# A change to a kernel

A Trainium2 kernel in raw Bass. Each change is traced through the code before it is run; then its result is given, and at the end why.

## The inputs

From the reference program:

~~~python
kernel_name = 'mk_macaron_d1_jaxref_r4_8f3172'
~~~

The reference program's inputs, by name, type and shape:

~~~text
L0_attn_x: float32 [2, 1024, 512]
L0_attn_w_qkv: float32 [1536, 512]
L0_attn_w_out: float32 [512, 512]
L0_attn_b_out: float32 [512]
L0_ffn_gate_up_proj: float32 [8, 704, 512]
L0_ffn_down_proj: float32 [8, 512, 352]
L0_ffn_router_w: float32 [8, 512]
~~~

## The kernel

This version passes the check below. Parts that the changes do not touch are left out, as marked.

~~~python
from contextlib import ExitStack, contextmanager
import concourse.bass as bass
from concourse import mybir
ALU = mybir.AluOpType
ACT = mybir.ActivationFunctionType
AX = mybir.AxisListType
F32 = mybir.dt.float32
F32R = mybir.dt.float32r
P = 128
BANK = 512
class Count:
    def __init__(self, seq, per_seq, credit=0):
        self.base, self.per_seq, self.n = seq * per_seq + credit, per_seq, 0
    def next(self, k=1):
        self.n += k
        return self.base + self.n
    def now(self):
        return self.base + self.n
    def ago(self, k):
        return self.base + (self.n - k)
@contextmanager
def looped(i, times, per_turn):
    before = [(c, c.base, c.n) for c in per_turn]
# ... lines 24 to 29 left out
def macaron_block(nc, x, w_gu, w_dn, w_router, w_qk, w_v, w_out, b_out, expert_rows, key_blocks, out):
    D = x.shape[1]
    KC = D // P
    SEQS = 2
    TOK = x.shape[0] // SEQS
    TT = TOK // P
    HALVES = TOK // BANK
    TPH = TT // HALVES
    NE = w_router.shape[2]
    PAIRS = w_dn.shape[0]
    TILES = 2 * PAIRS
    HEADS, DH = 16, 32
    HG = P // DH
    GROUPS = HEADS // HG
    STACK = 3 * DH
    SCALE = float(DH) ** -0.5
    EPS = 1e-5
# ... lines 47 to 53 stand in the diff
    GU = 2 * TILES * HALVES
    DN = 2 * PAIRS * TT + TT
    ST = GROUPS * HALVES * TT * 2
    STEPS = GROUPS * HALVES * TT
    STEP_LINKS = 3 * (7 + TT) + 2 * 9 + GROUPS * 2 * HALVES + HEADS * 2 + GROUPS * HALVES * 2 + 2
    assert AUX % 2 == 0 and DN % 2 == 0
    with ExitStack() as ctx:
        def sb(where, name, shape, dt=F32):
            return where.enter_context(nc.sbuf_tensor(name, shape, dt))
        def sem(name):
            return ctx.enter_context(nc.semaphore(name))
        x_sb = sb(ctx, "x_sb", [P, TT, D])
        hT_hi = sb(ctx, "hT_hi", [P, KC, TOK], F32R)
        hT_lo = sb(ctx, "hT_lo", [P, KC, TOK], F32R)
        ident = sb(ctx, "ident", [P, P])
        router_raw = sb(ctx, "router_raw", [P, KC, NE])
        router = sb(ctx, "router", [P, KC, 2 * NE], F32R)
        stats = sb(ctx, "stats", [P, TT, 6])
        moments = sb(ctx, "moments", [P, 5, TT])
        ln = sb(ctx, "ln", [P, 6, TT])
        block_rows = sb(ctx, "block_rows", [P, TT, P], F32R)
        head_rows = sb(ctx, "head_rows", [P, P], F32R)
        in_head = sb(ctx, "in_head", [P, HG, 1])
# ... lines 77 to 82 stand in the diff
            dn_lo = sb(moe, "dn_lo", [P, 4, D], F32R)
            silu = sb(moe, "silu", [P, 2, BANK])
            scaled = sb(moe, "scaled", [P, 2, BANK])
            acts = sb(moe, "acts", [P, 2, BANK])
            gu_raw = sb(moe, "gu_raw", [P, 2, 2 * KC * P])
            gu_hi = sb(moe, "gu_hi", [P, 2, 2 * KC * P], F32R)
            gu_lo = sb(moe, "gu_lo", [P, 2, 2 * KC * P], F32R)
            h_sb = sb(moe, "h_sb", [P, 2, D])
# ... lines 91 to 93 left out
            sel_all = sb(moe, "sel_all", [2 * NE, TILES, P])
            sel = sb(moe, "sel", [2 * NE, 2, P], F32R)
            logits_lo = sb(moe, "logits_lo", [P, TT, NE])
            logits = sb(moe, "logits", [P, TT, NE])
            top = sb(moe, "top", [P, TT, 1])
            shifted = sb(moe, "shifted", [P, TT, NE])
            expd = sb(moe, "expd", [P, TT, NE])
            beats = sb(moe, "beats", [P, NE, TT, NE])
            rank = sb(moe, "rank", [P, TT, NE])
            picked = sb(moe, "picked", [P, TT, NE])
            total = sb(moe, "total", [P, TT, 1])
# ... lines 105 to 111 stand in the diff
                qst.append(sb(att, f"qst{slot}", [P, HG, TOK], F32R))
                kst.append(sb(att, f"kst{slot}", [P, HG, TOK], F32R))
            probsT = sb(att, "probsT", [P, 2, HG, BANK])
            block_out = sb(att, "block_out", [P, TT, BANK])
            v_sb = sb(att, "v_sb", [P, TT, D])
# ... lines 117 to 135 left out
            w_hi = sb(att, "w_hi", [P, BANK], F32R)
            w_lo = sb(att, "w_lo", [P, BANK], F32R)
            term = sb(att, "term", [P, 2, BANK])
            acc = sb(att, "acc", [P, BANK])
# ... lines 140 to 146 stand in the diff
        head_in = [sem(f"head_in{h}") for h in range(HG)]
# ... lines 148 to 153 stand in the diff
        attn_w_hi, qk_w_hi = sem("attn_w_hi"), sem("qk_w_hi")
        probs_ready = sem("probs_ready")
        v_drained = sem("v_drained")
        ones_in_stack, beta_ready = sem("ones_in_stack"), sem("beta_ready")
        beta_zero = sem("beta_zero")
        out_copied = sem("out_copied")
        dve_step = sem("dve_step")
        var_ready, ln_ready, shifted_ready = sem("var_ready"), sem("ln_ready"), sem("shifted_ready")
        combine_ready, router_ready = sem("combine_ready"), sem("router_ready")
        aux_drained = sem("aux_drained")
        acts_done = sem("acts_done")
        act_hi_done, act_ready = sem("act_hi_done"), sem("act_ready")
        gu_lo_done, dn_lo_done = sem("gu_lo_done"), sem("dn_lo_done")
        attn_w_lo, qk_w_lo = sem("attn_w_lo"), sem("qk_w_lo")
        dn_drained = sem("dn_drained")
        below_ready, max_ready = sem("below_ready"), sem("max_ready")
        inv_ready = sem("inv_ready")
        sums_drained = sem("sums_drained")
        w_ready, outT_ready = sem("w_ready"), sem("outT_ready")
        aux_full, gate_full, up_full, dn_full = sem("aux_full"), sem("gate_full"), sem("up_full"), sem("dn_full")
        scores_full, out_full, v_full = sem("scores_full"), sem("out_full"), sem("v_full")
        probs_used = sem("probs_used")
        x_rows = x.rearrange("(s t p) d -> s p t d", s=SEQS, p=P)
# ... lines 177 to 183 stand in the diff
        FIRST_STEP = 3
        def queue_bank(k):
            if MOE_AUX + TT <= k < MOE_AUX + TT + ATT_AUX:
                return gu_ps[:, 2 + k % 4, :] if k % 4 < 2 else aux_ps[:, k % 4 - 2, :]
# ... lines 188 to 197 left out
        def attention_steps():
            steps = [[[], [], []] for _ in range(STEPS + 1)]
            for g in range(GROUPS):
                at = g * HALVES * TT
# ... lines 202 to 235 left out
        STACKED = GROUPS - 1
        HEAD_DMAS = 16 * 3 * 2
        def first_slot(part, lo, n):
            return (part * 2 + lo) * HALVES + n
# ... lines 240 to 255 stand in the diff
                            for s in range(2):
                                sp.wait_ge(gu_hi_done, hi_c.next())
                                sp.wait_ge(gu_lo_done, lo_c.next())
                                sp.dma_start(gu_raw[:, s, :], w_gu[i * 2 + s]).then_inc(gu_in[s], 16)
# ... lines 260 to 268 stand in the diff
                sp.dma_start(gu_raw[:].rearrange("p a d -> p (a d)"), w_v).then_inc(attn_w_in, 16)
                before_units = drained_c.next(MOE_AUX + TT)
                for g in range(GROUPS):
                    if g == 0:
                        sp.wait_ge(aux_drained, before_units)
                        sp.dma_start(first_out[:, 0, :], b_out.partition_broadcast(P)).then_inc(bias_in, 16)
                    else:
                        sp.wait_ge(aux_drained, before_units + (NUMBER[("proj", g - 1) + PROJ[-1]] + 1))
                    sp.dma_start(qk_raw[:].rearrange("p a c f -> p (a c f)"), w_qk[g]).then_inc(qk_w_in, 16)
                    if g == 1:
                        for h in range(HG):
                            for part in range(2):
                                for r in range(3):
                                    at = first_slot(part, r == 2 - part, 0)
# ... lines 283 to 285 left out
                    for k, (part, n) in enumerate(PROJ if g else []):
                        sp.wait_ge(aux_drained, before_units + (NUMBER[("proj", g, part, n)] + 1))
                        for r in range(3):
                            src = qkT_lo if r == 2 - part else qkT_hi
                            for h in range(HG):
                                sp.dma_start((kst if part else qst)[g % 2][r * DH:(r + 1) * DH, h, n * BANK:(n + 1) * BANK].bitcast(F32),
                                             src[h * DH:(h + 1) * DH, k % 2, :].bitcast(F32)).then_inc(stack_in[k], 16)
                sp.dma_start(wo_raw[:].rearrange("p c d -> p (c d)"), w_out).then_inc(attn_w_in, 16)
# ... lines 294 to 304 stand in the diff
            nc.gpsimd.memset(one_col[:], 0.0).then_inc(ident_zero, 1)
            pool.wait_ge(ident_zero, 2)
# ... lines 307 to 312 stand in the diff
                pool.wait_ge(bias_in, seq * 16 + 16)
                pool.wait_ge(aux_drained, drained_c.now())
                for t in range(TT):
                    nc.gpsimd.tensor_tensor(x_sb[:, t, :], x_sb[:, t, :], first_out[:, 0, :], ALU.add).then_inc(bias_added, 1)
                first = drained_c.now()
                for half in range(GROUPS * HALVES):
                    last = half == GROUPS * HALVES - 1
                    for j in range(1, TT):
                        pool.wait_ge(aux_drained, first + (NUMBER[("block", half, j)] + 1))
                        if half or j > 1:
                            pool.wait_ge(terms_added, seq * (GROUPS * HALVES * (TT - 1)) + (half * (TT - 1) + j - 1))
                        nc.gpsimd.tensor_tensor(acc[:], acc[:], term[:, j % 2, :], ALU.add).then_inc(terms_added, 1)
                    if not last:
                        pool.wait_ge(terms_added, seq * (GROUPS * HALVES * (TT - 1)) + (half + 1) * (TT - 1))
                        pool.wait_ge(inv_ready, seq * (GROUPS * HALVES - 1) + (half + 1))
                        if half == 0:
# ... lines 329 to 334 stand in the diff
            act.sem_inc(silu_ready, 2)
            act.sem_inc(gu_hi_done, 2)
            act.sem_inc(dn_hi_done, 1)
            act.sem_inc(probs_ready, 1)
            act.sem_inc(v_drained, 2)
            act.sem_inc(out_copied, 1)
            with act.Fori(0, SEQS) as seq:
                var_c, ln_c = Count(seq, 3), Count(seq, 3)
                full_c = Count(seq, AUX)
                drained_c = Count(seq, AUX, 2)
                shifted_c = Count(seq, 2)
                gin_c = [Count(seq, 2 * PAIRS), Count(seq, 2 * PAIRS)]
# ... lines 347 to 375 stand in the diff
                            act.wait_ge(acts_done, freed_c.next())
                            nc.scalar.activation(silu[:, n, :], gu_ps[:, n, :], ACT.Silu).then_inc(silu_ready, 1)
# ... lines 378 to 389 stand in the diff
                    pair(1, True, first=True)
                    per = {gin_c[0]: 2, gin_c[1]: 2, din_c: 2, gate_c: 4 * HALVES, up_c: 4 * HALVES,
                           freed_c: 4 * HALVES, dn_c: 2 * TT}
                    with act.Fori(0, LOOP_PAIRS) as i:
                        with looped(i, LOOP_PAIRS, per):
                            for k in range(2):
                                dn_c.next(TT)
                                pair(i * 2 + 2 + k, True, s0=2 * k)
                    dn_c.next(TT)
                    pair(PAIRS - 1, False)
                    act.wait_ge(up_full, up_c.now())
                    if split_v:
# ... lines 402 to 410 stand in the diff
                        nc.scalar.activation(kst[slot][STACK:STACK + 2 * TT, h, :].rearrange("r (j k) -> r j k", k=P),
                                             key_rows[STACK:STACK + 2 * TT, :].unsqueeze(2).to_broadcast([2 * TT, TT, P]),
                                             ACT.Copy).then_inc(ones_in_stack, 1)
                def split_qk(g):
                    act.wait_ge(qk_w_in, qin_c.next() * 16)
                    nc.scalar.activation(qk_hi[:], qk_raw[:], ACT.Copy).then_inc(qk_w_hi, 1)
                split_qk(0)
                act.wait_ge(aux_drained, drained_c.now())
# ... lines 419 to 441 left out
                for step, places in enumerate(attention_steps()):
# ... lines 443 to 459 left out
                    if step == WO_STEP:
                        act.wait_ge(attn_w_in, seq * 32 + 32)
                        for quarter in stack_in:
                            act.wait_ge(quarter, (seq + 1) * (STACKED * UNIT_DMAS))
# ... lines 464 to 470 stand in the diff
            v = nc.vector
            dve.sem_inc(aux_drained, 2)
            dve.sem_inc(acts_done, 2)
            dve.sem_inc(gu_lo_done, 2)
            dve.sem_inc(dn_lo_done, 1)
            dve.sem_inc(dn_drained, 2)
            dve.sem_inc(sums_drained, 1)
            dve.wait_ge(consts_done, 2)
            for j in range(TT):
                ins = v.tensor_copy(block_rows[:, j, :].rearrange("p (h d) -> p h d", d=DH),
# ... lines 481 to 491 left out
            with dve.Fori(0, SEQS) as seq:
                step_c = Count(seq, STEP_LINKS)
                full_c, drained_c = Count(seq, AUX), Count(seq, AUX, 2)
                std_c, exp_c = Count(seq, 3), Count(seq, 2)
                silu_c, up_c = Count(seq, GU, 2), Count(seq, GU)
                acts_c, act_hi_c = Count(seq, GU, 2), Count(seq, GU)
                ghi_c, dhi_c = Count(seq, 2 * TILES, 2), Count(seq, 2 * PAIRS, 1)
                dn_c = Count(seq, DN)
                qhi_c = Count(seq, GROUPS)
                def link(ins):
                    ins.then_inc(dve_step, 1)
                    dve.wait_ge(dve_step, step_c.next())
                def aux_unit():
                    bank = queue_bank(full_c.n)
# ... lines 506 to 515 stand in the diff
                    v.tensor_scalar(moments[:, 3, :], moments[:, 2, :], 1.0 / D, EPS, ALU.mult, ALU.add)
# ... lines 517 to 522 stand in the diff
                    link(v.scalar_tensor_tensor(out=ln[:, 3, :], in0=ln[:, 3, :], scalar=-0.5, in1=ln[:, 0, :],
                                                op0=ALU.mult, op1=ALU.mult))
                    link(v.scalar_tensor_tensor(out=ln[:, 4, :], in0=ln[:, 3, :], scalar=1.5, in1=ln[:, 2, :],
                                                op0=ALU.add, op1=ALU.mult))
                    v.scalar_tensor_tensor(out=ln[:, 5, :], in0=moments[:, 0, :], scalar=-0.5, in1=ln[:, 4, :],
                                           op0=ALU.mult, op1=ALU.mult).then_inc(ln_ready, 1)
                    for t in range(TT):
                        cols = slice(t * P, (t + 1) * P)
                        ps = aux_unit().rearrange("p (c q) -> p c q", c=KC)
# ... lines 532 to 537 stand in the diff
                    v.tensor_tensor(logits[:], ps[:, :, 0:NE], logits_lo[:], ALU.add).then_inc(aux_drained, 1)
                    dve.wait_ge(aux_drained, drained_c.now())
                    link(v.tensor_reduce(top[:], logits[:], AX.X, ALU.max))
                    v.tensor_tensor(shifted[:], logits[:], top[:].to_broadcast([P, TT, NE]),
                                    ALU.subtract).then_inc(shifted_ready, 1)
                    for e in range(NE):
                        for cols, op in ((slice(0, e + 1), ALU.is_gt), (slice(e + 1, NE), ALU.is_ge)):
                            k = cols.stop - cols.start
                            if k:
                                ins = v.tensor_tensor(beats[:, e, :, cols], logits[:, :, e:e + 1].to_broadcast([P, TT, k]),
# ... lines 548 to 562 left out
                def split_gu(s):
                    dve.wait_ge(gu_hi_done, ghi_c.next())
                    v.tensor_tensor(gu_lo[:, s, :], gu_raw[:, s, :], gu_hi[:, s, :].bitcast(F32),
                                    ALU.subtract).then_inc(gu_lo_done, 1)
                def evacuate(s0, split_next):
# ... lines 568 to 570 left out
                    for s in range(2):
                        for n in range(HALVES):
                            cols = slice(n * BANK, (n + 1) * BANK)
# ... lines 574 to 576 left out
                            dve.wait_ge(up_full, up_c.next())
                            dve.wait_ge(aux_drained, drained_c.now())
                            v.tensor_tensor(acts[:, n, :], scaled[:, n, :], gu_ps[:, 2 + n, :],
                                            ALU.mult).then_inc(acts_done, 1)
                            dve.wait_ge(acts_done, acts_c.next())
                            v.tensor_copy(act_hi[:, s0 + s, cols], acts[:, n, :]).then_inc(act_hi_done, 1)
                            dve.wait_ge(act_hi_done, act_hi_c.next())
                            v.tensor_tensor(act_lo[:, s0 + s, cols], acts[:, n, :],
# ... lines 585 to 604 stand in the diff
                        with looped(i, LOOP_PAIRS, per):
                            evacuate(0, True)
                            add_down()
                            evacuate(2, True)
# ... lines 609 to 620 stand in the diff
                    dve.wait_ge(qk_w_hi, qhi_c.next())
                    v.tensor_tensor(qk_lo[:], qk_raw[:], qk_hi[:].bitcast(F32), ALU.subtract).then_inc(qk_w_lo, 1)
                split_qk()
                def proj_unit(g, part, n):
                    k = PROJ.index((part, n))
                    if g:
                        hi, lo = qkT_hi[:, k % 2, :], qkT_lo[:, k % 2, :]
                    else:
                        hi, lo = block_out[:, first_slot(part, 0, n), :].bitcast(F32R), block_out[:, first_slot(part, 1, n), :]
# ... lines 630 to 656 left out
                def weights(half):
                    n = half % HALVES
                    dve.wait_ge(probs_used, seq * STEPS + (2 + (half + 1) * TT))
                    if half:
                        dve.wait_ge(terms_added, seq * (GROUPS * HALVES * (TT - 1)) + (half * (TT - 1) - 1))
                    v.tensor_tensor(term[:, 0, :], dn_ps[:, 1, :], betaT[:, n * BANK:(n + 1) * BANK],
                                    ALU.mult).then_inc(sums_drained, 1)
                    dve.wait_ge(sums_drained, seq * (GROUPS * HALVES) + (half + 2))
                    link(v.tensor_copy(w_hi[:], term[:, 0, :]))
                    v.tensor_tensor(w_lo[:], term[:, 0, :], w_hi[:].bitcast(F32), ALU.subtract).then_inc(w_ready, 1)
# ... lines 667 to 680 left out
                def split_out(src, half):
                    g, n = divmod(half, HALVES)
                    cols = slice(n * BANK, (n + 1) * BANK)
# ... lines 684 to 706 left out
                for step, places in enumerate(attention_steps()):
# ... lines 708 to 719 left out
                    for place in range(3):
                        for u in places[place]:
# ... lines 722 to 725 left out
                            elif u[0] == "beta":
                                v.tensor_copy(betaT[:, u[2] * BANK:(u[2] + 1) * BANK], aux_unit()).then_inc(aux_drained, 1)
                            else:
                                finish_unit(u)
                        if place == 1 and step and step % TT == 0:
                            weights(step // TT - 1)
# ... lines 732 to 737 stand in the diff
                    if t == 2:
                        finish(GROUPS * HALVES - 1)
# ... lines 740 to 746 stand in the diff
        @block.tensor
        def _(pe):
            def product(ps, lhs, rhs, last=None):
                parts = [(c, a, b) for a, b in ((0, 0), (0, 1), (1, 0)) for c in range(KC)]
                for n, (c, a, b) in enumerate(parts):
                    mm = pe.matmul(ps, lhs(c, a), rhs(c, b), start=n == 0, stop=n == len(parts) - 1)
                return mm
            pe.sem_inc(probs_used, 2)
            pe.wait_ge(consts_done, 2)
            pe.wait_ge(router_ready, 5)
            with pe.Fori(0, SEQS) as seq:
                h_c = Count(seq, 3 * TT)
                aux_c = Count(seq, AUX)
                gate_c, up_c = Count(seq, GU), Count(seq, GU)
                ghi_c, glo_c = Count(seq, 2 * TILES, 2), Count(seq, 2 * TILES, 2)
                dhi_c, dlo_c = Count(seq, 2 * PAIRS, 1), Count(seq, 2 * PAIRS, 1)
                act_c = Count(seq, GU)
                dn_c = Count(seq, DN)
# ... lines 765 to 768 left out
                def aux_bank():
                    k = aux_c.n
                    aux_c.next()
                    pe.wait_ge(aux_drained, aux_c.ago(2) if MOE_AUX + TT <= k < MOE_AUX + TT + ATT_AUX else aux_c.now())
                    return queue_bank(k)
                def drained(unit):
# ... lines 775 to 805 stand in the diff
                    pe.wait_ge(dn_lo_done, dlo_c.next())
                    for t in range(TT):
                        cols = slice(t * P, (t + 1) * P)
                        at = dn_c.n % 2
                        pe.wait_ge(dn_drained, dn_c.next())
                        parts = [(s, a, b) for a, b in ((0, 0), (0, 1), (1, 0)) for s in (s0, s0 + 1)]
                        for n, (s, a, b) in enumerate(parts):
# ... lines 813 to 843 stand in the diff
                    pe.wait_ge(combine_ready, cw_c.next())
                    for n in range(HALVES):
                        ps = aux_bank()
                        for q in range(TPH):
                            mm = pe.transpose(ps[0:2 * NE, q * P:(q + 1) * P],
                                              combine_s[:, n * TPH + q, :].bitcast(F32), ident[:])
# ... lines 850 to 856 stand in the diff
                def w512(c, lo):
                    w = (gu_lo if lo else gu_hi)[:].rearrange("p a (b d) -> p (a b) d", d=D)
                    return w[:, c, :]
                pe.wait_ge(silu_ready, gate_c.now() + 2)
                def v_tile(t):
                    pe.wait_ge(v_drained, seq * TT + (t + 1))
                    product(gu_ps[:, t % 2, :], lambda c, lo: hT(lo, c, slice(t * P, (t + 1) * P)), w512).then_inc(v_full, 1)
# ... lines 864 to 870 left out
                def a_unit(g, u):
                    if u[0] == "scores":
# ... lines 873 to 879 left out
                        mm = pe.matmul(ps, qst[g % 2][0:STACK, h, qt * P:(qt + 1) * P],
                                       kst[g % 2][0:STACK, h, kh * BANK:(kh + 1) * BANK], start=True, stop=True)
                    else:
# ... lines 883 to 886 left out
                        for c in range(TPH):
                            mm = pe.transpose(ps[0:2 * TT, c * P:(c + 1) * P],
                                              neg_max_s[:, n * TPH + c, :, :].rearrange("p j b -> p (j b)").bitcast(F32), ident[:])
                    mm.then_inc(aux_full, 1)
                def beta_unit(g, n):
# ... lines 892 to 894 left out
                    for c in range(TPH):
                        mm = pe.transpose(ps[:, c * P:(c + 1) * P],
# ... lines 897 to 907 left out
                def probs_v(step):
# ... lines 909 to 913 left out
                    for h in range(HG):
                        mm = pe.matmul(dn_ps[h * DH:(h + 1) * DH, 0, :], v_sb[:, kt, g * P + h * DH:g * P + (h + 1) * DH],
                                       probsT[:, step % 2, h, :], start=True, stop=True, tile_position=(0, h * DH))
                    mm.then_inc(out_full, 1)
                def roinv_sums(step):
# ... lines 919 to 921 left out
                    for h in range(HG):
                        mm = pe.matmul(dn_ps[h * DH:(h + 1) * DH, 1, :], one_col[:, DH - 1 - kt:2 * DH - 1 - kt],
# ... lines 924 to 978 left out
def kernel(L0_attn_x, L0_attn_w_qkv, L0_attn_w_out, L0_attn_b_out, L0_ffn_gate_up_proj, L0_ffn_down_proj,
# ... lines 980 to 986 left out
    D = shape[-1]
    KC = D // P
    E, H2, _ = L0_ffn_gate_up_proj.shape
    H = H2 // 2
    TILES = E * H // P
# ... lines 992 to 995 left out
    router = own(np.asarray(L0_ffn_router_w).T.reshape(KC, P, E).transpose(1, 0, 2))
# ... lines 997 to 1002 left out
    expert_rows = np.tile(np.equal(np.arange(E)[:, None], rows[None, :]), (2, 1)).astype(np.float32)
# ... lines 1004 to 1014 left out
~~~

## The check

Each version is built for the chip and then run in the instruction-level simulator with its race detector on. The run must end, and the outputs must be finite and agree with the reference within bounds. A version can fail by a data race, a semaphore race, a deadlock, NaN or inf, wrong values, a read of memory that it has not written, or a refusal by the build. The simulator fills memory that was never written with NaN and refuses most reads of bytes that still belong to an earlier tile.

## Change 1, to the kernel above

~~~diff
--- before.py
+++ after.py
@@ -47,7 +47,7 @@
     LOOP_PAIRS = (PAIRS - 3) // 2
     assert TILES * P == expert_rows.shape[1] and PAIRS == 3 + 2 * LOOP_PAIRS and HALVES == 2
     A_UNITS = HG * (TT * HALVES + HALVES)
-    MOE_AUX = TT + 1 + HALVES + TILES * HALVES
+    MOE_AUX = TT + HALVES + 1 + HALVES + TILES * HALVES
     FINISH = GROUPS * HALVES * (1 + TT)
     ATT_AUX = GROUPS * (2 * HALVES + A_UNITS + HALVES) + FINISH
     AUX = 2 * MOE_AUX + TT + ATT_AUX
@@ -77,6 +77,7 @@
         one_col = sb(ctx, "one_col", [P, 2 * DH - 1])
         key_rows = sb(ctx, "key_rows", [P, TT])
         inv_sum = sb(ctx, "inv_sum", [P, BANK])
+        table_out = sb(ctx, "table_out", [P, 1])
         with ExitStack() as moe:
             dn_raw = sb(moe, "dn_raw", [P, 2, D])
             dn_hi = sb(moe, "dn_hi", [P, 4, D], F32R)
@@ -105,7 +106,10 @@
             inv_total = sb(moe, "inv_total", [P, TT, 1])
             combine = sb(moe, "combine", [P, TT, NE])
             combine_s = sb(moe, "combine_s", [P, TT, 2 * NE], F32R)
+            with ExitStack() as under_combineT:
+                logitsT_sb = sb(under_combineT, "logitsT_sb", [2 * NE, TOK])
             combineT = sb(moe, "combineT", [2 * NE, TOK], F32R)
+            x_first = sb(moe, "x_first", [P, TT, D])
         with ExitStack() as att:
             qst, kst = [], []
             for slot in range(2):
@@ -140,7 +144,9 @@
         gu_ps = ctx.enter_context(nc.psum_tensor("gu_ps", [P, 4, BANK], F32))
         aux_ps = ctx.enter_context(nc.psum_tensor("aux_ps", [P, 2, BANK], F32))
         dn_ps = ctx.enter_context(nc.psum_tensor("dn_ps", [P, 2, BANK], F32))
-        x_in, x_out, const_in, bias_in = sem("x_in"), sem("x_out"), sem("const_in"), sem("bias_in")
+        x_in = [sem(f"x_in{n}") for n in range(HALVES)]
+        x_out = [sem(f"x_out{n}") for n in range(HALVES)]
+        const_in, bias_in = sem("const_in"), sem("bias_in")
         gu_in = [sem("gu_in0"), sem("gu_in1")]
         dn_in, sel_in, attn_w_in, qk_w_in = sem("dn_in"), sem("sel_in"), sem("attn_w_in"), sem("qk_w_in")
         stack_in = [sem(f"stack_in{k}") for k in range(2 * HALVES)]
@@ -148,6 +154,7 @@
         ident_zero, consts_done = sem("ident_zero"), sem("consts_done")
         bias_added, terms_added = sem("bias_added"), sem("terms_added")
         mean_ready = sem("mean_ready")
+        x_free = sem("x_free")
         std_ready, h_ready, exp_ready = sem("std_ready"), sem("h_ready"), sem("exp_ready")
         silu_ready = sem("silu_ready")
         gu_hi_done, dn_hi_done = sem("gu_hi_done"), sem("dn_hi_done")
@@ -177,7 +184,7 @@
         out_rows = out.rearrange("(s t p) d -> s p t d", s=SEQS, p=P)
         WO_STEP = (GROUPS - 1) * HALVES * TT + 1
         SPLIT_STEP = 5
-        INVERT_STEP = [TT - 2, 2]
+        INVERT_STEP = [TT - 1, 2]
         V_AHEAD = 2
         PROJ = [(0, 0), (1, 0), (0, 1), (1, 1)]
         PROJ_STEP = {(0, 0): TT - 1, (1, 0): TT + TPH - 1, (0, 1): 2 * TT - 1, (1, 1): 2 * TT - 1}
@@ -240,16 +247,15 @@
         block = ctx.enter_context(nc.Block())
         @block.sync
         def _(sp):
-            sp.sem_inc(x_out, 16)
             sp.dma_start(router_raw[:], w_router).then_inc(const_in, 16)
             sp.dma_start(key_rows[STACK:STACK + 2 * TT, :], key_blocks).then_inc(const_in, 16)
+            def load_sel():
+                sp.dma_start(sel_all[:].rearrange("e j r -> e (j r)"), expert_rows).then_inc(sel_in, 16)
+            load_sel()
             with sp.Fori(0, SEQS) as seq:
                 hi_c, lo_c = Count(seq, 2 * TILES), Count(seq, 2 * TILES)
                 dhi_c, dlo_c = Count(seq, 2 * PAIRS), Count(seq, 2 * PAIRS)
                 drained_c = Count(seq, AUX, 2)
-                dn_c = Count(seq, DN, 2)
-                def load_sel():
-                    sp.dma_start(sel_all[:].rearrange("e j r -> e (j r)"), expert_rows).then_inc(sel_in, 16)
                 def load_moe():
                     with sp.Fori(0, PAIRS) as i:
                         with looped(i, PAIRS, {hi_c: 2, lo_c: 2, dhi_c: 1, dlo_c: 1}):
@@ -260,9 +266,9 @@
                             sp.wait_ge(dn_hi_done, dhi_c.next())
                             sp.wait_ge(dn_lo_done, dlo_c.next())
                             sp.dma_start(dn_raw[:].rearrange("p a d -> p (a d)"), w_dn[i]).then_inc(dn_in, 16)
-                sp.wait_ge(x_out, seq * 16 + 16)
-                sp.dma_start(x_sb[:], x_rows[seq]).then_inc(x_in, 16)
-                load_sel()
+                for n in range(HALVES):
+                    tiles = slice(n * TPH, (n + 1) * TPH)
+                    sp.dma_start(x_first[:, tiles, :], x_rows[seq][:, tiles, :]).then_inc(x_in[n], 16)
                 load_moe()
                 sp.wait_ge(gu_hi_done, hi_c.now() + 2)
                 sp.wait_ge(gu_lo_done, lo_c.now() + 2)
@@ -294,11 +300,8 @@
                 sp.wait_ge(probs_used, seq * STEPS + (2 + STEPS))
                 load_sel()
                 load_moe()
-                dn_c.next(PAIRS * TT + TT)
-                dn_c.next(PAIRS * TT)
-                sp.wait_ge(dn_drained, dn_c.now())
-                sp.dma_start(out_rows[seq], x_sb[:]).then_inc(x_out, 16)
-            sp.wait_ge(x_out, 16 * (SEQS + 1))
+            for stored in x_out:
+                sp.wait_ge(stored, 16 * SEQS)
         @block.gpsimd
         def _(pool):
             nc.gpsimd.memset(ident[:], 0.0).then_inc(ident_zero, 1)
@@ -307,6 +310,7 @@
             nc.gpsimd.memset(one_col[:, DH - 1:DH], 1.0).then_inc(consts_done, 1)
             nc.gpsimd.affine_select(out=ident[:], in_=ident[:], compare_op=ALU.not_equal, fill=1.0, base=0,
                                     pattern=[[-1, P]], channel_multiplier=1).then_inc(consts_done, 1)
+            pool.sem_inc(x_free, 1)
             with pool.Fori(0, SEQS) as seq:
                 drained_c = Count(seq, AUX, 2)
                 drained_c.next(MOE_AUX + TT)
@@ -329,6 +333,13 @@
                             pool.wait_ge(bias_added, (seq + 1) * TT)
                         nc.gpsimd.tensor_tensor(first_out[:, half, :] if half < HALVES else acc[:], acc[:], inv_sum[:],
                                                 ALU.mult).then_inc(mean_ready, 1)
+                for n in range(HALVES):
+                    pool.wait_ge(dn_drained, seq * DN + (2 + DN - (HALVES - 1 - n) * TPH))
+                    tiles = slice(n * TPH, (n + 1) * TPH)
+                    pool.dma_start(out_rows[seq][:, tiles, :], x_sb[:, tiles, :]).then_inc(x_out[n], 16)
+                for n in range(HALVES):
+                    pool.wait_ge(x_out[n], (seq + 1) * 16)
+                pool.sem_inc(x_free, 1)
         @block.scalar
         def _(act):
             act.wait_ge(consts_done, 2)
@@ -347,29 +358,35 @@
                 din_c = Count(seq, 2 * PAIRS)
                 gate_c, up_c, freed_c = Count(seq, GU), Count(seq, GU), Count(seq, GU)
                 dn_c = Count(seq, DN)
-                qin_c, sel_c = Count(seq, GROUPS), Count(seq, 2)
+                qin_c = Count(seq, GROUPS)
                 scores_c, used_c, out_c = Count(seq, ST), Count(seq, STEPS), Count(seq, STEPS)
                 below_c = Count(seq, HEADS)
-                def layer_norm():
+                def load_table(function):
+                    nc.scalar.activation(table_out[:], ident[:, 0:1], function)
+                def layer_norm(src, router=False):
+                    load_table(ACT.Sqrt)
                     act.wait_ge(var_ready, var_c.next())
                     nc.scalar.activation(ln[:, 1, :], ln[:, 0, :], ACT.Sqrt).then_inc(std_ready, 1)
                     act.wait_ge(ln_ready, ln_c.next())
                     for t in range(TT):
                         if t >= 2:
-                            act.wait_ge(aux_full, full_c.next())
-                        nc.scalar.activation(h_sb[:, t % 2, :], x_sb[:, t, :], ACT.Identity,
+                            act.wait_ge(aux_full, full_c.next(2 if router and t - 2 == TPH else 1))
+                        nc.scalar.activation(h_sb[:, t % 2, :], src[:, t, :], ACT.Identity,
                                              scale=ln[:, 4, t:t + 1], bias=ln[:, 5, t:t + 1]).then_inc(h_ready, 1)
                     full_c.next(2)
                 def split_gu(s, j):
                     act.wait_ge(gu_in[s], gin_c[s].next() * 16)
                     nc.scalar.activation(sel[:, s, :], sel_all[:, bass.ds(j, 1), :], ACT.Copy)
                     nc.scalar.activation(gu_hi[:, s, :], gu_raw[:, s, :], ACT.Copy).then_inc(gu_hi_done, 1)
+                def split_dn(s0):
+                    act.wait_ge(dn_in, din_c.next() * 16)
+                    nc.scalar.activation(dn_hi[:, s0:s0 + 2, :], dn_raw[:], ACT.Copy).then_inc(dn_hi_done, 1)
                 def pair(p, split_next, first=False, s0=None):
                     s0 = s0 if s0 is not None else 2 * (p % 2)
                     if not first:
                         act.wait_ge(dn_full, dn_c.now())
-                    act.wait_ge(dn_in, din_c.next() * 16)
-                    nc.scalar.activation(dn_hi[:, s0:s0 + 2, :], dn_raw[:], ACT.Copy).then_inc(dn_hi_done, 1)
+                    if not (first and s0 == 0):
+                        split_dn(s0)
                     for s in range(2):
                         for n in range(HALVES):
                             act.wait_ge(gate_full, gate_c.next())
@@ -378,12 +395,16 @@
                         up_c.next(HALVES)
                         if split_next:
                             act.wait_ge(up_full, up_c.now())
+                            if first and s0 == 0:
+                                act.wait_ge(acts_done, up_c.now() + 2)
                             split_gu(s, p * 2 + 2 + s)
-                def moe(split_v):
-                    act.wait_ge(sel_in, sel_c.next() * 16)
+                def moe(src, split_v):
+                    act.wait_ge(sel_in, seq * 16 + (16 if split_v else 32))
                     split_gu(0, 0)
                     split_gu(1, 1)
-                    layer_norm()
+                    layer_norm(src, router=True)
+                    split_dn(0)
+                    load_table(ACT.Exp)
                     act.wait_ge(shifted_ready, shifted_c.next())
                     nc.scalar.activation(expd[:], shifted[:], ACT.Exp).then_inc(exp_ready, 1)
                     pair(0, True, first=True)
@@ -402,9 +423,9 @@
                         act.wait_ge(attn_w_in, seq * 32 + 16)
                         nc.scalar.activation(gu_hi[:], gu_raw[:], ACT.Copy).then_inc(attn_w_hi, 1)
                     dn_c.next(2 * TT)
-                moe(True)
+                moe(x_first, True)
                 full_c.n = MOE_AUX
-                layer_norm()
+                layer_norm(x_sb)
                 drained_c.next(MOE_AUX + TT)
                 def ones_for_max(slot):
                     for h in range(HG):
@@ -464,7 +485,7 @@
                         nc.scalar.activation(wo_hi[:], wo_raw[:], ACT.Copy).then_inc(attn_w_hi, 1)
                 dn_c.next(TT)
                 full_c.n = AUX - MOE_AUX
-                moe(False)
+                moe(x_sb, False)
                 assert dn_c.n == DN and gate_c.n == GU and used_c.n == STEPS
         @block.vector
         def _(dve):
@@ -506,10 +527,7 @@
                     dve.wait_ge(aux_full, full_c.next())
                     drained_c.next()
                     return bank
-                def layer_norm():
-                    for t in range(TT):
-                        stat = v.bn_stats(stats[:, t, :], x_sb[:, t, :])
-                    link(stat)
+                def layer_norm(before_std=None, router=False):
                     v.tensor_tensor(moments[:, 0, :], stats[:, :, 1], stats[:, :, 4], ALU.add)
                     v.tensor_tensor(moments[:, 1, :], stats[:, :, 1], stats[:, :, 4], ALU.subtract)
                     link(v.tensor_tensor(moments[:, 2, :], stats[:, :, 2], stats[:, :, 5], ALU.add))
@@ -517,6 +535,8 @@
                     link(v.scalar_tensor_tensor(out=moments[:, 4, :], in0=moments[:, 1, :], scalar=0.25,
                                                 in1=moments[:, 1, :], op0=ALU.mult, op1=ALU.mult))
                     v.tensor_tensor(ln[:, 0, :], moments[:, 3, :], moments[:, 4, :], ALU.add).then_inc(var_ready, 1)
+                    if before_std:
+                        before_std()
                     dve.wait_ge(std_ready, std_c.next())
                     link(v.reciprocal(ln[:, 2, :], ln[:, 1, :]))
                     link(v.tensor_tensor(ln[:, 3, :], ln[:, 2, :], ln[:, 2, :], ALU.mult))
@@ -532,6 +552,9 @@
                         link(v.tensor_copy(hT_hi[:, :, cols], ps))
                         v.tensor_tensor(hT_lo[:, :, cols], ps, hT_hi[:, :, cols].bitcast(F32),
                                         ALU.subtract).then_inc(aux_drained, 1)
+                        if router and (t + 1) % TPH == 0:
+                            half = slice((t // TPH) * BANK, (t // TPH + 1) * BANK)
+                            v.tensor_copy(logitsT_sb[:, half], aux_unit()[0:2 * NE, :]).then_inc(aux_drained, 1)
                 def route():
                     ps = aux_unit()[:, 0:TT * 2 * NE].rearrange("p (t e) -> p t e", t=TT)
                     link(v.tensor_copy(logits_lo[:], ps[:, :, NE:2 * NE]))
@@ -585,20 +608,33 @@
                                             act_hi[:, s0 + s, cols].bitcast(F32), ALU.subtract).then_inc(act_ready, 1)
                         if split_next:
                             split_gu(s)
-                def add_down():
+                def tile_stats(t):
+                    dve.wait_ge(dn_drained, dn_c.now() + (1 if t < TT - 1 else 2))
+                    ins = v.bn_stats(stats[:, t, :], x_sb[:, t, :])
+                    if t == TT - 1:
+                        link(ins)
+                def add_down(src=x_sb, last=False):
                     for t in range(TT):
                         at = dn_c.n % 2
                         dve.wait_ge(dn_full, dn_c.next())
-                        v.scalar_tensor_tensor(out=x_sb[:, t, :], in0=dn_ps[:, at, :], scalar=0.5, in1=x_sb[:, t, :],
+                        v.scalar_tensor_tensor(out=x_sb[:, t, :], in0=dn_ps[:, at, :], scalar=0.5, in1=src[:, t, :],
                                                op0=ALU.mult, op1=ALU.add).then_inc(dn_drained, 1)
-                def moe(split_v):
-                    layer_norm()
-                    split_gu(0)
-                    split_gu(1)
+                        if last and t:
+                            tile_stats(t - 1)
+                    if last:
+                        tile_stats(TT - 1)
+                def moe(first):
+                    if first:
+                        layer_norm(before_std=lambda: split_gu(0), router=True)
+                        split_gu(1)
+                    else:
+                        layer_norm(router=True)
                     route()
                     evacuate(0, True)
                     evacuate(2, True)
-                    add_down()
+                    if first:
+                        dve.wait_ge(x_free, seq + 1)
+                    add_down(x_first if first else x_sb)
                     per = {full_c: 4 * HALVES, drained_c: 4 * HALVES, silu_c: 4 * HALVES, up_c: 4 * HALVES,
                            acts_c: 4 * HALVES, act_hi_c: 4 * HALVES, ghi_c: 4, dhi_c: 2, dn_c: 2 * TT}
                     with dve.Fori(0, LOOP_PAIRS) as i:
@@ -609,12 +645,15 @@
                             add_down()
                     evacuate(0, False)
                     add_down()
-                    if split_v:
+                    if first:
                         dve.wait_ge(attn_w_hi, seq * 2 + 1)
                         v.tensor_tensor(gu_lo[:], gu_raw[:], gu_hi[:].bitcast(F32), ALU.subtract).then_inc(attn_w_lo, 1)
-                    add_down()
-                    dve.wait_ge(dn_drained, dn_c.now() + 2)
-                dve.wait_ge(x_in, seq * 16 + 16)
+                    add_down(last=first)
+                for t in range(TT):
+                    if t % TPH == 0:
+                        dve.wait_ge(x_in[t // TPH], seq * 16 + 16)
+                    stat = v.bn_stats(stats[:, t, :], x_first[:, t, :])
+                link(stat)
                 moe(True)
                 layer_norm()
                 def split_qk():
@@ -732,6 +771,8 @@
                 finish(GROUPS * HALVES - 2)
                 for u in last_units():
                     finish_unit(u)
+                split_gu(0)
+                split_gu(1)
                 dve.wait_ge(aux_drained, before_units + (NUMBER[("sum", GROUPS * HALVES - 1)] + 1))
                 dve.wait_ge(bias_added, (seq + 1) * TT)
                 for t in range(TT):
@@ -740,7 +781,9 @@
                     at = dn_c.n % 2
                     dve.wait_ge(dn_full, dn_c.next())
                     v.tensor_tensor(x_sb[:, t, :], dn_ps[:, at, :], x_sb[:, t, :], ALU.add).then_inc(dn_drained, 1)
-                dve.wait_ge(dn_drained, dn_c.now() + 2)
+                    if t:
+                        tile_stats(t - 1)
+                tile_stats(TT - 1)
                 moe(False)
                 assert step_c.n == STEP_LINKS, step_c.n
                 assert full_c.n == AUX and dn_c.n == DN and up_c.n == GU
@@ -775,31 +818,37 @@
                     pe.wait_ge(aux_drained, aux_c.base + (unit + 1 + 2))
                 def hT(lo, c, cols):
                     return (hT_lo if lo else hT_hi)[:, c, cols]
-                def layer_norm():
-                    for t in range(TT):
+                def transposes(tiles):
+                    for t in tiles:
                         pe.wait_ge(h_ready, h_c.next())
                         ps = aux_bank()
                         for c in range(KC):
                             mm = pe.transpose(ps[:, c * P:(c + 1) * P], h_sb[:, t % 2, c * P:(c + 1) * P], ident[:])
                         mm.then_inc(aux_full, 1)
-                def unit(s, n, before_combine=None):
-                    sl, cols = s % 2, slice(n * BANK, (n + 1) * BANK)
-                    def w(part):
-                        return lambda c, lo: (gu_lo if lo else gu_hi)[:, sl, (part * KC + c) * P:(part * KC + c + 1) * P]
+                def weights(s, part):
+                    return lambda c, lo: (gu_lo if lo else gu_hi)[:, s % 2, (part * KC + c) * P:(part * KC + c + 1) * P]
+                def weights_split():
+                    pe.wait_ge(gu_hi_done, ghi_c.next())
+                    pe.wait_ge(gu_lo_done, glo_c.next())
+                def gate(s, n):
                     pe.wait_ge(silu_ready, gate_c.next())
-                    product(gu_ps[:, n, :], w(0), lambda c, lo: hT(lo, c, cols)).then_inc(gate_full, 1)
-                    if before_combine:
-                        before_combine()
+                    product(gu_ps[:, n, :], weights(s, 0),
+                            lambda c, lo: hT(lo, c, slice(n * BANK, (n + 1) * BANK))).then_inc(gate_full, 1)
+                def combine_weights(s, n):
                     ps = aux_bank()
-                    pe.matmul(ps, sel[:, sl, :], combineT[:, cols], start=True, stop=True).then_inc(aux_full, 1)
+                    pe.matmul(ps, sel[:, s % 2, :], combineT[:, n * BANK:(n + 1) * BANK],
+                              start=True, stop=True).then_inc(aux_full, 1)
+                def up(s, n):
                     pe.wait_ge(acts_done, up_c.next())
-                    product(gu_ps[:, 2 + n, :], w(1), lambda c, lo: hT(lo, c, cols)).then_inc(up_full, 1)
-                def gate_up(s0, before_combine=None):
+                    product(gu_ps[:, 2 + n, :], weights(s, 1),
+                            lambda c, lo: hT(lo, c, slice(n * BANK, (n + 1) * BANK))).then_inc(up_full, 1)
+                def gate_up():
                     for s in range(2):
-                        pe.wait_ge(gu_hi_done, ghi_c.next())
-                        pe.wait_ge(gu_lo_done, glo_c.next())
+                        weights_split()
                         for n in range(HALVES):
-                            unit(s, n, before_combine if (s, n) == (0, 0) else None)
+                            gate(s, n)
+                            combine_weights(s, n)
+                            up(s, n)
                 def down(s0):
                     pe.wait_ge(act_ready, act_c.next(2 * HALVES))
                     pe.wait_ge(dn_hi_done, dhi_c.next())
@@ -813,31 +862,56 @@
                             mm = pe.matmul(dn_ps[:, at, :], (act_lo if a else act_hi)[:, s, cols],
                                            (dn_lo if b else dn_hi)[:, s, :], start=n == 0, stop=n == len(parts) - 1)
                         mm.then_inc(dn_full, 1)
-                def moe():
-                    first = aux_c.n
-                    layer_norm()
+                def logitsT(n):
+                    cols = slice(n * BANK, (n + 1) * BANK)
+                    ps = aux_bank()
+                    for c in range(KC):
+                        pe.matmul(ps[0:2 * NE, :], router[:, c, :], hT_hi[:, c, cols], start=c == 0, stop=False)
+                    for c in range(KC):
+                        mm = pe.matmul(ps[0:NE, :], router[:, c, 0:NE], hT_lo[:, c, cols], start=False, stop=c == KC - 1)
+                    mm.then_inc(aux_full, 1)
+                def logits():
+                    drained(aux_c.n - 1)
                     ps = aux_bank()
                     for t in range(TT):
-                        drained(first + t)
-                        cols = slice(t * P, (t + 1) * P)
-                        lg = ps[:, t * 2 * NE:(t + 1) * 2 * NE]
-                        for c in range(KC):
-                            pe.matmul(lg, hT_hi[:, c, cols], router[:, c, :], start=c == 0, stop=False)
-                        for c in range(KC):
-                            mm = pe.matmul(lg[:, 0:NE], hT_lo[:, c, cols], router[:, c, 0:NE], start=False, stop=c == KC - 1)
+                        mm = pe.matmul(ps[:, t * 2 * NE:(t + 1) * 2 * NE], logitsT_sb[:, t * P:(t + 1) * P],
+                                       ident[0:2 * NE, 0:2 * NE], start=True, stop=True)
                     mm.then_inc(aux_full, 1)
-                    gate_up(0, before_combine=combine_rows)
-                    gate_up(2)
+                def first_pair():
+                    transposes(range(TPH))
+                    weights_split()
+                    drained(aux_c.n - 1)
+                    gate(0, 0)
+                    logitsT(0)
+                    transposes(range(TPH, TT))
+                    drained(aux_c.n - 1)
+                    logitsT(1)
+                    up(0, 0)
+                    logits()
+                    gate(0, 1)
+                    up(0, 1)
+                    weights_split()
+                    for n in range(HALVES):
+                        gate(1, n)
+                    combine_rows()
+                    for n in range(HALVES):
+                        combine_weights(0, n)
+                    for n in range(HALVES):
+                        combine_weights(1, n)
+                        up(1, n)
+                def moe():
+                    first_pair()
+                    gate_up()
                     down(0)
                     per = {aux_c: 4 * HALVES, gate_c: 4 * HALVES, up_c: 4 * HALVES, ghi_c: 4, glo_c: 4,
                            dhi_c: 2, dlo_c: 2, act_c: 4 * HALVES, dn_c: 2 * TT}
                     with pe.Fori(0, LOOP_PAIRS) as i:
                         with looped(i, LOOP_PAIRS, per):
-                            gate_up(0)
+                            gate_up()
                             down(2)
-                            gate_up(2)
+                            gate_up()
                             down(0)
-                    gate_up(0)
+                    gate_up()
                     down(2)
                     down(0)
                 def combine_rows():
@@ -850,7 +924,7 @@
                         mm.then_inc(aux_full, 1)
                     drained(aux_c.n - 1)
                 moe()
-                layer_norm()
+                transposes(range(TT))
                 drained(aux_c.n - 1)
                 pe.wait_ge(attn_w_hi, seq * 2 + 1)
                 pe.wait_ge(attn_w_lo, seq * 2 + 1)
~~~

### Trace

1. The hunks in diff order:
- `MOE_AUX` grows by HALVES.
- New SBUF: `table_out`, `logitsT_sb` (freed, then `combineT` laid over it), `x_first`.
- `x_in`, `x_out` become per-half lists; `x_free` is added.
- `INVERT_STEP[0]` moves from TT-2 to TT-1.
- sync: one `load_sel` hoisted before the loop; x goes to `x_first`; the store leaves this queue.
- gpsimd: stores halves of `x_sb`, increments `x_free`.
- scalar: table preloads, `layer_norm(src, router)`, `split_dn`, an `acts_done` wait, new `sel_in` counts.
- vector: `tile_stats`, `logitsT` evacuation, earlier `split_gu`, `add_down(src, last)`.
- tensor: `first_pair`, with `logitsT`, `logits`, and reordered gate, combine and up.

2. Do the aux units agree between tensor and vector? With TT=8, TPH=4, the tensor queue issues transposes 0-3, `logitsT(0)`, transposes 4-7, `logitsT(1)`, `logits`, two combine rows, then combine weights (0,0),(0,1),(1,0),(1,1). Vector drains four tiles, then one `logitsT`, four more, another, then `route`, then `evacuate` in (s,n) order. That is 8+2+1+2 plus TILES*HALVES, which is the new `MOE_AUX`. The counts agree.

3. Does scalar count the extra unit when reusing `h_sb`? At t=2..5 the wait is 1..4. At t=6, t-2==TPH, so `next(2)` gives 6: transposes 0-3, `logitsT(0)`, transpose 4. At t=7 it is 7. Each wait names transpose t-2.

4. Can `first_pair` deadlock? `gate(0,0)` needs one real `gu_lo_done` (credit 2, wait 3); vector supplies it in `before_std` on the first MoE and before the output projection on the second. The second `weights_split` needs `split_gu(1)`, which on the first MoE follows vector's layer norm; the transposes and `logitsT(1)` that norm needs are already issued. `up(0,0)` and `gate(0,1)` run on credits. `gate(1,0)` needs `silu_ready` 3, so the silu of (0,0); scalar reaches it after `shifted_ready`, and `logits()` precedes `gate(0,1)`. `gate(1,1)` needs the silu of (0,1), which needs `gate_full` 2, from the already issued `gate(0,1)`, and `acts_done` 2, the credit.

5. Scalar then waits `acts_done` at 2+2=4, so both (0,n) products must finish. These need `combine_weights(0,n)`, issued after `gate(1,1)` and `combine_rows`, neither of which needs the waiting split. `combine_weights(1,0)` needs (0,0) drained, which vector does before its multiply by up. No cycle. This wait also protects `sel[:, 0, :]`, because `up(0,n)` now precedes its combine matmul. For s=1 the combine precedes `up(1,n)`, so `up_full` covers it.

6. Vector now waits for second-MoE `gu_hi_done` before the output projection. Could that cycle? Scalar's `split_gu(0, 0)` needs `gu_in`, which sync issues after `probs_used` reaches STEPS; none of these waits on the projection. It closes. Where does `gu_lo` lie over attention? The buffers `dn_raw` to `gu_lo` total 4+8+8+4+4+4+8+8+8=56 KiB (KC=4). The attention scope starts with four `qst`/`kst` buffers of 16 KiB, 64 KiB in all. So `gu_lo` lies on score operands, finished before the last `probs_used`, and the chain to vector runs through `gu_in` and `gu_hi_done`.

7. `logitsT_sb` and `combineT` share bytes with equal shapes. Vector writes both halves, tensor waits `drained(aux_c.n - 1)` and reads; `combineT` is written only after later combine transposes on the same tensor queue complete. The Trainium skill states that matmuls complete in program order. On the next MoE the old `combineT` reads were completed through `aux_full`. No stale read.

8. Are the new matmuls legal and numerically right? Output [2*NE, 512] is one bank. `start` occurs only at c==0, then the low part adds on rows 0:NE, whose bits are set. Rows NE:2*NE hold the high activation times the low router part, as before. `logits()` multiplies by an F32 identity block, with K=2*NE and M=128, which transposes into the layout `route` reads. No operand is of a wrong memory.

9. Does shifting `MOE_AUX` by 2 upset `queue_bank`, whose attention phase uses k%4? TILES=2*odd, so the attention start moves from 3 to 1 modulo 4. Tensor runs `drained(aux_c.n - 1)` before attention, so every bank is free at entry. At exit, unit k waits until k-2 is drained and parity still selects the aux bank. `up(0,0)` in bank 2 comes after a full drain. Clean.

10. Is `x_sb` reused too early? `x_free` starts at 1, so sequence 0 passes; sequence 1 needs 2, which gpsimd adds after both `x_out[n]` reach 16. Each store waits `2+DN-(1-n)*4` plus the base, so tiles 0-3 are final for n=0 and all for n=1. Final sync waits are 32 on each store semaphore, two stores each. Closed.

11. `tile_stats(t-1)` waits now+1: with credit 2 that is now-1 real drains, exactly tile t-1; the last waits now+2. Each of the three norms still gets one `link` for its statistics, so `STEP_LINKS` holds.

12. `x_first` is loaded for sequence 1 with no explicit wait. Sync has passed the late second-MoE `gu_lo_done` and `dn_lo_done` waits, and scalar's layer norm there needed vector's projection. So attention readers of those bytes are done, as are sequence 0's reads of `x_first`. In the other direction, `b_out` and `w_qk` loads wait `MOE_AUX + TT` drains, after the last `add_down`. Whether some attention buffer under `x_first` is initialised once before the loop (lines 481-491) is not printed.

13. `sel_in`: waits 16, 32, then 32, 48 against one load plus one per sequence. The reuse of `sel_all` in sequence 1 has no overwrite in between. `split_dn(0)` is skipped in exactly one pair, so `din_c` matches. `table_out` is written only by scalar, whose waits for `ln_ready` or `acts_done` stand between those writes, from `ident`, which is complete; sqrt and exp of 0 or 1 are finite.

14. `INVERT_STEP` feeds lines left out; one step later cannot be checked there. Space: `x_first` adds 16 KiB to a scope sharing bytes with attention, and no full total can be formed; the printed part leaves ample room.

15. No fault follows from the printed lines. The riskiest new access is the rewrite of `sel[:, 0, :]` after the reordered combine, closed by `act.wait_ge(acts_done, up_c.now() + 2)`. The residual risk is the hidden invert schedule and the bytes under `x_first`. The forecast is a pass.

Verdict before the run: it passes the check (chance of passing: 77 in 100).

### Result

The version passed the check.

## Why change 1 passed

A near version failed with a data race:

~~~text
RaceCondition: Single-core race (core 0)
WRITE(h_sb) without proper synchronization with prior op READ(h_sb) which is PE instruction #37, but this WRITE is only synchronized with PE instructions through #36.
Prior Instruction I-6904 :  PE Matmult wait:S[aux_drained]>=R[PE_tmp_6869] out=[dt.float32@aux_ps_set+512:[[1024, 128], [1, 128]]] in=[dt.float32@ident_set:[[128, 128], [1, 128]], dt.float32@h_sb_set:[[1024, 128], [1, 128]]] start_tensor_calc=True stop_tensor_calc=True is_transpose=True tile_size=(128, 128) tile_position=(0, 0) 
[cut]
~~~

From that version to this one:

~~~diff
--- before.py
+++ after.py
@@ -364,5 +364,5 @@
                 def load_table(function):
                     nc.scalar.activation(table_out[:], ident[:, 0:1], function)
-                def layer_norm(src):
+                def layer_norm(src, router=False):
                     load_table(ACT.Sqrt)
                     act.wait_ge(var_ready, var_c.next())
@@ -371,5 +371,5 @@
                     for t in range(TT):
                         if t >= 2:
-                            act.wait_ge(aux_full, full_c.next())
+                            act.wait_ge(aux_full, full_c.next(2 if router and t - 2 == TPH else 1))
                         nc.scalar.activation(h_sb[:, t % 2, :], src[:, t, :], ACT.Identity,
                                              scale=ln[:, 4, t:t + 1], bias=ln[:, 5, t:t + 1]).then_inc(h_ready, 1)
@@ -403,5 +403,5 @@
                     split_gu(0, 0)
                     split_gu(1, 1)
-                    layer_norm(src)
+                    layer_norm(src, router=True)
                     split_dn(0)
                     load_table(ACT.Exp)
~~~

The place that could most easily break is scalar's reuse of the two `h_sb` slots. Tensor now issues `logitsT(0)` between transposes 3 and 4, and its last matmul also increments `aux_full`. From then on, the transpose of tile t completes as unit t+2 of the MoE, not t+1.

`act.wait_ge(aux_full, full_c.next(2 if router and t - 2 == TPH else 1))` allows for it. With TPH=4, the waits for t=2 to 7 are 1, 2, 3, 4, 6, 7; units 6 and 7 are transposes 4 and 5. The plain norm keeps steps of 1.

The near version had `full_c.next()` throughout, so t=6 waited for 5, which `logitsT(0)` meets, and t=7 waited for 6, which is transpose 4. The write of `h_sb` was then ordered one PE increment short of the transpose that read the slot. The message says this: a write of `h_sb` against a PE transpose reading it, "PE instruction #37", synchronised only "through #36". Its `h_sb` operand starts at slot 0, so the tile read is an even one. Before transpose 4 come 16 transpose matmuls, 12 matmuls of `gate(0, 0)` and 8 of `logitsT(0)`; if only matmuls are counted, from 1, #36 is the last of `logitsT(0)` and #37 the first of transpose 4, so the write is t=6 over transpose 4.

The deciding rule comes from the code and the message: where a counted wait on the semaphore that the reader increments is what orders the overwrite, it must include every increment on that semaphore up to and including the reader's own.

On a chip. No chip run of this version is shown, and a pass in the simulator leaves that open.

The trace in hindsight. Step 3 decided it: it recounted the `h_sb` waits as 1 to 4, 6 and 7, each naming the transpose of tile t-2.





Step 12 leaves lines 481-491 open and step 14 the use of `INVERT_STEP` and the space total; the pass settles these for the simulator and build only.

To carry over. When a producer unit is inserted into a stream counted by one semaphore, recount at every consumer, including the one that skips the new unit, which increment each wait value now names.
